# A change to a kernel

A Trainium2 kernel in raw Bass. Each change is traced through the code before it is run; then its result is given, and at the end why.

## The inputs

The reference program's inputs, by name, type and shape:

~~~text
x: float32 [32, 64, 128]
ctx_1024: float32 [32, 64, 128]
fside_Bx16xSxS2_0: float32 [32, 16, 64, 64]
L0_xattn_Wq1: float32 [16, 128, 8]
L0_xattn_Wk1: float32 [16, 128, 8]
L0_xattn_Wv1: float32 [16, 128, 8]
L0_xattn_Wq2: float32 [16, 128, 8]
L0_xattn_Wk2: float32 [16, 128, 8]
L0_xattn_Wv2: float32 [16, 128, 8]
L0_xattn_ln1_g: float32 [128]
L0_xattn_ln1_b: float32 [128]
L0_xattn_ln2_g: float32 [128]
L0_xattn_ln2_b: float32 [128]
L0_xattn_ln3_g: float32 [128]
L0_xattn_ln3_b: float32 [128]
L0_xattn_fc1_w: float32 [128, 128]
L0_xattn_fc1_b: float32 [128]
L0_xattn_fc2_w: float32 [128, 128]
L0_xattn_fc2_b: float32 [128]
L1_xattn_wq: float32 [128, 1024]
L1_xattn_bq: float32 [1024]
L1_xattn_wk: float32 [128, 1024]
L1_xattn_bk: float32 [1024]
L1_xattn_wv: float32 [128, 1024]
L1_xattn_bv: float32 [1024]
L1_xattn_wo: float32 [1024, 128]
L1_xattn_bo: float32 [128]
L1_xattn_ln_g: float32 [128]
L1_xattn_ln_b: float32 [128]
~~~

## The kernel

This version passes the check below. Parts that the changes do not touch are left out, as marked.

~~~python
from contextlib import ExitStack
import numpy as np
import concourse.bass as bass
from concourse import mybir
F32 = mybir.dt.float32
BF16 = mybir.dt.bfloat16
F32R = mybir.dt.float32r
ALU = mybir.AluOpType
ACT = mybir.ActivationFunctionType
AX = mybir.AxisListType
P = 128
B, S, D, H = 32, 64, 128, 16
PAIRS = B // 2
DK0 = D // H
DK1 = 64
HD = H * DK1
J = H // 2
HALF = H * S // 2
EPS0, EPS1 = 1e-5, 1e-6
BIG = -1e30
SLOT = 16
CONST = dict(ident=P, blockones=P, hmask=H, vmask=P, row1=1, power=1, eps0=1, eps1=1)
def constants():
    p = np.arange(P)
    c = {
        "ident": np.eye(P),
        "blockones": p[:, None] // S == p[None] // S,
        "hmask": p[:, None] // DK0 == np.arange(H)[None],
        "vmask": p[:, None] // S == (np.arange(P)[None] // DK0) % 2,
        "row1": p[:, None] % S + 1,
        "power": np.full((P, 1), -0.5),
        "eps0": np.full((P, 1), EPS0),
        "eps1": np.full((P, 1), EPS1),
    }
    return np.concatenate([c[k].astype(np.float32) for k in CONST], axis=1)
def bass_two_blocks(nc, consts, columns, x, xT, ctxn, ctxT, fs, Wq1, Wk1, Wv1, Wq2, Wk2, Wv2, fc1T, fc2T,
                    vecs, fc1b, wq, wk, wvT, wo, bq, bk, bv, out):
    with ExitStack() as stack:
        def sb(name, shape, dt=F32):
            return stack.enter_context(nc.sbuf_tensor(name, shape, dt))
        def ps(name):
            return stack.enter_context(nc.psum_tensor(name, [P, HALF], F32))
        def sem(name):
            return stack.enter_context(nc.semaphore(name))
        cst = sb("cst", [P, sum(CONST.values())])
        at, cut = {}, 0
        for k, w in CONST.items():
            at[k] = cst[:, cut:cut + w]
            cut += w
        ident = at["ident"]
        bones = sb("bones", [P, P], BF16)
        bigid = sb("bigid", [P, P], BF16)
        iota_f, iota = sb("iota_f", [P, S * H]), sb("iota", [P, S, H], BF16)
        W = {}
        for n in ("Wq1", "Wk1", "Wv1", "Wq2", "Wk2", "Wv2", "fc1T", "fc2T"):
            W[n] = sb(n + "_sb", [P, P])
        wq_sb, wk_sb = sb("wq_sb", [P, HD]), sb("wk_sb", [P, HD])
        wvT_sb, wo_sb = sb("wvT_sb", [P, J, D]), sb("wo_sb", [P, J, D])
        wvo_hi, wvo_lo = sb("wvo_hi", [P, 2, J, D], F32R), sb("wvo_lo", [P, 2, J, D], F32R)
        VEC = ("ln1_g", "ln1_b", "ln2_g", "ln2_b", "ln3_g", "ln3_b", "ln_g", "ln_b", "bo", "fc2_b")
        vec_sb = sb("vec_sb", [P, len(VEC), D])
        vec = {n: vec_sb[:, k, :] for k, n in enumerate(VEC)}
# ... lines 63 to 66 left out
        w_self, w_columns, w_block0, w_block1, w_fold = (
            sem(n) for n in ("w_self", "w_columns", "w_block0", "w_block1", "w_fold"))
        ready, zeroed = sem("ready"), sem("zeroed")
        bvo_ready, wvo_ready, wvo_high, wvo_split = (
            sem(n) for n in ("bvo_ready", "wvo_ready", "wvo_high", "wvo_split"))
        class Chain:
            pass
        def attention(name):
            a = Chain()
            a.E, a.X = ps(name + "_E"), ps(name + "_X")
            a.qk = sb(name + "_qk", [P, 2, P])
            a.kblk = sb(name + "_kblk", [P, H, P])
            a.q0 = sb(name + "_q0", [P, 2, H])
            a.nz = sb(name + "_nz", [P, H], BF16)
            a.thr = sb(name + "_thr", [P, H], BF16)
            a.lenpos = sb(name + "_lenpos", [P, H])
            a.mask = sb(name + "_mask", [P, S, H], BF16)
            a.mx = sb(name + "_mx", [P, H])
            a.S = sb(name + "_S", [P, H * S])
            a.V = sb(name + "_V", [P, 2, H, SLOT])
            a.PT = sb(name + "_PT", [P, H * S])
            a.zT = sb(name + "_zT", [P, 2, P])
            a.den = sb(name + "_den", [P, H])
            a.rd = sb(name + "_rd", [P, H])
            a.zn = sb(name + "_zn", [P, D])
            a.s_qkv = sem(name + "_qkv")
# ... lines 93 to 95 left out
            a.s_kblk = sem(name + "_kblk")
# ... lines 97 to 100 left out
            a.s_mask = sem(name + "_mask")
# ... lines 102 to 129 left out
        A, Bc = attention("A"), attention("B")
# ... lines 131 to 134 left out
        A.xT, A.xn, A.am = sb("A_xT", [P, P]), sb("A_xn", [P, D]), sb("A_am", [P, 1])
# ... lines 136 to 143 left out
        C = Chain()
        C.E, C.X = [ps("C_E0"), ps("C_E1")], [ps("C_X0"), ps("C_X1")]
# ... lines 146 to 153 left out
        C.s_cTl = sem("C_cTl")
        C.s_fl = sem("C_fl")
        C.s_k = sem("C_k")
        C.s_ks = sem("C_ks")
        C.s_kz = sem("C_kz")
        C.s_v = sem("C_v")
        C.s_vs = sem("C_vs")
        C.s_vz = sem("C_vz")
        C.s_chi = sem("C_chi")
        C.s_clo = sem("C_clo")
        C.s_x3t = sem("C_x3t")
        C.s_x3ts = sem("C_x3ts")
        C.s_x3r = sem("C_x3r")
        C.s_q = sem("C_q")
        C.s_qs = sem("C_qs")
        C.s_e = sem("C_e")
        C.s_s = sem("C_s")
        C.s_max = sem("C_max")
        C.s_sub = sem("C_sub")
        C.s_p = sem("C_p")
        C.s_den = sem("C_den")
        C.s_rd = sem("C_rd")
        C.s_nrm = sem("C_nrm")
        C.s_pt = sem("C_pt")
        C.s_pts = sem("C_pts")
        C.s_o = sem("C_o")
        s_st = sem("s_stored")
        passed, sp_passed = sem("passed"), sem("sp_passed")
        def first_pair(n):
            return isinstance(n, int) and n == 0
        def reused(n):
            return not isinstance(n, int) or n > 0
        def heads(ap):
            return ap.rearrange("p (h t) -> p h t", t=S)
        def run(steps):
            def body(i):
                for chain, step, ahead in ORDER:
                    fn = steps.get(chain + "." + step)
                    n = i + ahead
                    if fn and not (isinstance(n, int) and not 0 <= n < PAIRS):
                        fn(n)
            for i in range(-AHEAD, PAIRS):
                body(i)
        block = stack.enter_context(nc.Block())
        @block.sync
        def _(sp):
            def pair(ap, n):
                return ap[bass.ds(n * P, P), :]
            def load_x(n):
                if reused(n):
                    sp.wait_ge(A.s_qkv, n)
                sp.dma_start(A.xT[:], xT[:, bass.ds(n * P, P)]).then_inc(s_xTl, 16)
                if reused(n):
                    sp.wait_ge(L1.s_y, n)
                sp.dma_start(A.xn[:], pair(x, n)).then_inc(s_xnl, 16)
            def load_cn(n):
                if reused(n):
                    sp.wait_ge(s_cm, 3 * n)
                sp.dma_start(cn[:], pair(ctxn, n)).then_inc(s_cnl, 16)
            def load_c(n):
                if reused(n):
                    sp.wait_ge(C.s_v, 4 * n)
                    sp.sem_inc(sp_passed, 1)
                sp.dma_start(cT[:], ctxT[:, bass.ds(n * P, P)]).then_inc(C.s_cTl, 16)
            def load_f(n):
                if reused(n):
                    sp.wait_ge(C.s_s, 2 * n)
                sp.dma_start(f[:].rearrange("p h t -> p (h t)"), pair(fs, n)).then_inc(C.s_fl, 16)
            load_x(0)
            for n, ap in (("Wq1", Wq1), ("Wk1", Wk1), ("Wv1", Wv1)):
                sp.dma_start(W[n][:], ap).then_inc(w_self, 16)
            sp.dma_start(cst[:], consts).then_inc(w_self, 16)
            sp.dma_start(iota_f[:], columns.to_broadcast([P, S * H])).then_inc(w_columns, 16)
            for t, ap in ((wvT_sb, wvT), (wo_sb, wo)):
                sp.dma_start(t[:], ap.rearrange("(j p) d -> p j d", p=P)).then_inc(w_fold, 16)
            for n, ap in (("Wq2", Wq2), ("Wk2", Wk2), ("Wv2", Wv2), ("fc1T", fc1T), ("fc2T", fc2T)):
                sp.dma_start(W[n][:], ap).then_inc(w_block0, 16)
            sp.dma_start(vec_sb[:], vecs.rearrange("(o v) d -> o v d", o=1).to_broadcast([P, len(VEC), D])
                         ).then_inc(w_block0, 16)
            sp.dma_start(fc1b_sb[:], fc1b).then_inc(w_block0, 16)
            load_cn(0)
            for t, ap in ((bq_sb, bq), (bk_sb, bk), (bv_sb, bv)):
# ... lines 236 to 240 left out
            def next_pair(load):
                def step(n):
                    if isinstance(n, int) and n + 1 >= PAIRS:
                        return
                    load(n + 1)
                return step
            def kz(n):
                sp.wait_ge(C.s_ks, 2 * n + 2)
                if reused(n):
                    sp.wait_ge(C.s_e, 2 * n)
                if first_pair(n):
                    sp.wait_ge(zeroed, 1)
                for hl in range(2):
                    r = slice(64 * hl, 64 * hl + 64)
                    sp.dma_start(Kz[r, hl], kst[r]).then_inc(C.s_kz, 16)
            def vz(n):
                if reused(n):
                    sp.wait_ge(C.s_o, 2 * n)
                sp.wait_ge(C.s_vs, 4 * n + 4)
                for hl in range(2):
                    for b in range(2):
                        sp.dma_start(VW[S * hl:S * hl + S, b], vst[S * b:S * b + S, hl]).then_inc(C.s_vz, 16)
            def store(n):
                sp.wait_ge(L4.s_out, n + 1)
                sp.dma_start(pair(out, n), osb[:]).then_inc(s_st, 16)
# ... lines 266 to 269 left out
        def _(pe):
            mm, tr = nc.tensor.matmul, nc.tensor.transpose
            def fold_weights(part):
                if part == 0:
                    pe.wait_ge(w_fold, 16 * 2)
                hl, q = part // 2, part % 2
                r = slice(DK1 * hl, DK1 * hl + DK1)
                for j in range(4):
                    last = mm((C.X, C.E)[hl][q][:, j * P:(j + 1) * P], wvT_sb[r, 4 * q + j], wo_sb[r, 4 * q + j],
                              start=True, stop=True)
                last.then_inc(wvo_ready, 1)
            def qkv(a, wqkv, xq, xkv):
                def step(n):
                    if a is A:
                        pe.wait_ge(s_xTl, 16 * n + 16)
                        if reused(n):
                            pe.wait_ge(A.s_zn, 3 * n)
                    else:
                        pe.wait_ge(s_xts, n + 1)
                        if first_pair(n):
                            pe.wait_ge(w_block0, 16 * 10)
                    mm(a.X[:, 0:P], wqkv[0][:], xq, start=True, stop=True)
                    mm(a.X[:, P:2 * P], wqkv[1][:], xkv, start=True, stop=True)
                    for b in range(2):
                        for r in range(2):
                            last = mm(a.X[S * r:S * r + S, (2 + b) * P:(3 + b) * P], xkv[:, S * b:S * b + S],
                                      wqkv[2][:], start=True, stop=True)
                    last.then_inc(a.s_qkv, 1)
                return step
            def e0(a):
                def step(n):
                    pe.wait_ge(a.s_q0, 2 * n + 2)
                    if reused(n) and a is A:
                        pe.wait_ge(A.s_zts, n)
                    if reused(n) and a is Bc:
                        pe.wait_ge(s_ffn, n)
                    for b in range(2):
                        last = mm(a.E[S * b:S * b + S, 0:H], a.qk[:, 1, S * b:S * b + S], a.q0[:, b], start=True,
                                  stop=True)
                    last.then_inc(a.s_e0, 1)
                return step
            def cnt(a):
                def step(n):
                    pe.wait_ge(a.s_nz, n + 1)
                    mm(a.E[:, H:2 * H], bones[:], a.nz[:], start=True, stop=True).then_inc(a.s_cnt, 1)
                return step
            def energy(a, hf):
                def step(n):
                    pe.wait_ge(a.s_kblk, 2 * n + 1 + hf)
                    if hf == 0:
                        pe.wait_ge(a.s_thr, 2 * n + 2)
                    else:
                        pe.wait_ge(a.s_sub, 2 * n + 1)
                    for b in range(2):
                        mm(a.E[S * b:S * b + S, :], a.qk[:, 0, S * b:S * b + S],
                           a.kblk[:, 8 * hf:8 * hf + 8, S * b:S * b + S], start=True, stop=False,
                           skip_group_check=True)
                    pe.wait_ge(a.s_mask, n + 1)
                    mm(a.E[:, :], bigid[:], a.mask[:, :, 8 * hf:8 * hf + 8].rearrange("p t h -> p h t"),
                       start=False, stop=True, skip_group_check=True).then_inc(a.s_e, 1)
                    if a is A and first_pair(n):
                        fold_weights(hf)
                return step
            def pt(a, hf):
                def step(n):
                    pe.wait_ge(a.s_p, 2 * n + 1 + hf)
                    if hf == 0:
                        pe.wait_ge(a.s_v, 2 * n + 2)
                    else:
                        pe.wait_ge(a.s_pts, 2 * n + 1)
                    for j in range(4):
                        last = tr(a.X[:, j * P:(j + 1) * P], a.S[:, (4 * hf + j) * P:(4 * hf + j + 1) * P], ident)
                    last.then_inc(a.s_pt, 1)
                    if a is A and first_pair(n):
                        fold_weights(2 + hf)
                return step
            def pv(a, hf):
                def step(n):
                    pe.wait_ge(a.s_pts, 2 * n + 1 + hf)
                    pe.wait_ge(a.s_sub, 2 * n + 2)
                    for j in range(4 * hf, 4 * hf + 4):
                        for b in range(2):
                            q = 32 * (j % 4)
                            c = (j // 4) * P + S * b
                            last = mm(a.E[q:q + 32, c:c + S], a.V[:, b, 2 * j:2 * j + 2].rearrange("p a c -> p (a c)"),
                                      a.PT[:, j * P + S * b:j * P + S * b + S], start=True, stop=True)
                    last.then_inc(a.s_zt, 1)
                return step
            def z(a):
                def step(n):
                    pe.wait_ge(a.s_zts, n + 1)
                    for c in range(2):
                        last = tr(a.X[:, c * P:(c + 1) * P], a.zT[:, c], ident)
                    last.then_inc(a.s_z, 1)
                return step
            def b_tr(n):
                pe.wait_ge(s_cm, 3 * n + 3)
                if reused(n):
                    pe.wait_ge(Bc.s_zn, 3 * n)
                tr(Bc.X[:, 0:P], x1r[:, 0:D], ident)
                tr(Bc.X[:, P:2 * P], cm[:], ident).then_inc(s_xt, 1)
            def f1(n):
                pe.wait_ge(L2.s_out, n + 1)
                tr(Bc.E[:, 0:P], x2[:], ident).then_inc(s_f1, 1)
            def f2(n):
                pe.wait_ge(s_f1s, n + 1)
                mm(Bc.E[:, P:2 * P], W["fc1T"][:], x2T[:], start=True, stop=True).then_inc(s_f2, 1)
            def f3(n):
                pe.wait_ge(s_f2s, n + 1)
                mm(Bc.E[:, 2 * P:3 * P], hT[:], W["fc2T"][:], start=True, stop=True).then_inc(s_f3, 1)
            def c_k(g):
                def step(n):
                    if g == 0:
                        pe.wait_ge(C.s_cTl, 16 * n + 16)
                    if g == 0 and first_pair(n):
                        pe.wait_ge(w_block0, 16 * 10)
                        pe.wait_ge(wvo_split, 4)
                        for j in range(J):
                            last = mm(C.X[1][:, 0:D], bv_sb[:, j:j + 1].to_broadcast([P, P]), wo_sb[:, j],
                                      start=(j == 0), stop=(j == J - 1))
                        last.then_inc(bvo_ready, 1)
                        pe.wait_ge(w_block1, 16 * 2)
                    if reused(n):
                        pe.wait_ge(C.s_vs, 4 * n)
                    if g == 1:
                        pe.wait_ge(C.s_ks, 2 * n + 1)
                    for j in range(4):
                        c = (4 * g + j) * P
                        last = mm(C.X[0][:, j * P:(j + 1) * P], wk_sb[:, c:c + P], cT[:], start=True, stop=True)
                    last.then_inc(C.s_k, 1)
                return step
            def c_v(m):
                hl, q = m // 2, m % 2
                def step(n):
                    pe.wait_ge(C.s_clo, n + 1)
                    if m == 0:
                        pe.wait_ge(C.s_ks, 2 * n + 2)
                    else:
                        pe.wait_ge(C.s_vs, 4 * n + m)
                    hi, lo = (w[:, hl, 4 * q:4 * q + 4].rearrange("p j d -> p (j d)") for w in (wvo_hi, wvo_lo))
                    mm(C.X[0][:, :], cT_hi[:], hi, start=True, stop=False)
                    mm(C.X[0][:, :], cT_hi[:], lo, start=False, stop=False)
                    mm(C.X[0][:, :], cT_lo[:], hi, start=False, stop=True).then_inc(C.s_v, 1)
                return step
            def c_x3t(n):
                pe.wait_ge(L3.s_out, n + 1)
                if reused(n):
                    pe.wait_ge(C.s_pts, 2 * n)
                if first_pair(n):
                    pe.wait_ge(wvo_split, 4)
                tr(C.E[0][:, 0:P], h2[:], ident).then_inc(C.s_x3t, 1)
            def c_q(g):
                def step(n):
                    pe.wait_ge(C.s_x3ts, n + 1)
                    for j in range(4):
                        c = (4 * g + j) * P
                        last = mm(C.E[g][:, j * P:(j + 1) * P], wq_sb[:, c:c + P], x3T[:], start=True, stop=True)
                    last.then_inc(C.s_q, 1)
                return step
            def c_e(g):
                def step(n):
                    pe.wait_ge(C.s_qs, 2 * n + 1 + g)
                    if g == 0:
                        pe.wait_ge(C.s_kz, 32 * n + 32)
                    for j in range(4):
                        for b in range(2):
                            last = mm(C.E[g][S * b:S * b + S, j * P:(j + 1) * P], qT[:, 4 * g + j, S * b:S * b + S],
                                      Kz[:, :, 4 * g + j, S * b:S * b + S], start=True, stop=True)
                    last.then_inc(C.s_e, 1)
                return step
            def c_pt(g):
                def step(n):
                    pe.wait_ge(C.s_nrm, 2 * n + 1 + g)
                    for j in range(4):
                        c = (4 * g + j) * P
                        last = tr(C.E[g][:, j * P:(j + 1) * P], Pc[:, c:c + P], ident)
                    last.then_inc(C.s_pt, 1)
                return step
            def c_o(g):
                def step(n):
                    pe.wait_ge(C.s_pts, 2 * n + 1 + g)
                    if g == 0:
                        pe.wait_ge(C.s_vz, 64 * n + 64)
                        if reused(n):
                            pe.wait_ge(L4.s_y, n)
                        if first_pair(n):
                            pe.wait_ge(bvo_ready, 2)
                    for j in range(4 * g, 4 * g + 4):
                        for b in range(2):
                            c = j * P + S * b
                            last = mm(C.X[1][S * b:S * b + S, 0:D], PTc[:, c:c + S], VW[:, b, j],
                                      start=(j == 0), stop=(j == J - 1), skip_group_check=True)
                    last.then_inc(C.s_o, 1)
                return step
            steps = {"B.tr": b_tr, "B.f1": f1, "B.f2": f2, "B.f3": f3, "C.x3t": c_x3t,
                     "A.qkv": qkv(A, [W[n] for n in ("Wq1", "Wk1", "Wv1")], A.xT[:], A.xT[:]),
                     "B.qkv": qkv(Bc, [W[n] for n in ("Wq2", "Wk2", "Wv2")], xc[:, 0], xc[:, 1])}
            for g in range(2):
                steps |= {f"C.k_{g}": c_k(g), f"C.v_{g}": c_v(g), f"C.v_{g + 2}": c_v(g + 2),
                          f"C.q_{g}": c_q(g), f"C.e_{g}": c_e(g), f"C.pt_{g}": c_pt(g), f"C.o_{g}": c_o(g)}
            for nm, a in (("A", A), ("B", Bc)):
                steps |= {nm + ".e0": e0(a), nm + ".cnt": cnt(a), nm + ".e_0": energy(a, 0), nm + ".e_1": energy(a, 1),
                          nm + ".pt_0": pt(a, 0), nm + ".pt_1": pt(a, 1),
                          nm + ".pv_0": pv(a, 0), nm + ".pv_1": pv(a, 1), nm + ".z": z(a)}
            pe.wait_ge(w_self, 16 * 4)
            run(steps)
        @block.scalar
        def _(act):
            def copy_folded(part):
                act.wait_ge(wvo_ready, part + 1)
                hl, q = part // 2, part % 2
                act.copy(wvo_hi[:, hl, 4 * q:4 * q + 4].rearrange("p j d -> p (j d)"),
                         (C.X, C.E)[hl][q][:, :]).then_inc(wvo_high, 1)
            def qk(a):
                def step(n):
                    act.wait_ge(a.s_qkv, n + 1)
                    act.copy(a.qk[:].rearrange("p a c -> p (a c)"), a.X[:, 0:2 * P]).then_inc(a.s_qk, 1)
                return step
            def exp(a, hf):
                def step(n):
                    act.wait_ge(a.s_sub, 2 * n + 1 + hf)
                    v = a.S[:, hf * HALF:(hf + 1) * HALF]
                    act.activation(v, v, ACT.Exp, scale=float(DK0) ** -0.5).then_inc(a.s_p, 1)
                    if a is A and first_pair(n):
                        copy_folded(hf)
                return step
            def pts(a, hf):
                def step(n):
                    act.wait_ge(a.s_pt, 2 * n + 1 + hf)
                    act.copy(a.PT[:, hf * HALF:(hf + 1) * HALF], a.X[:, :]).then_inc(a.s_pts, 1)
                    if a is A and first_pair(n):
                        copy_folded(2 + hf)
                return step
            def zts(a):
                def step(n):
                    act.wait_ge(a.s_zt, 2 * n + 2)
                    act.copy(a.zT[:].rearrange("p a c -> p (a c)"), a.E[:, 0:2 * P]).then_inc(a.s_zts, 1)
                return step
            def h1c(n):
                act.wait_ge(L1.s_out, n + 1)
                act.wait_ge(s_m0, 2 * n + 2)
                if reused(n):
                    act.wait_ge(L2.s_y, n)
                act.copy(x1r[:], h1[:]).then_inc(s_h1c, 1)
            def xts(n):
                act.wait_ge(s_xt, n + 1)
                act.copy(xc[:].rearrange("p a c -> p (a c)"), Bc.X[:, 0:2 * P]).then_inc(s_xts, 1)
            def f1s(n):
                act.wait_ge(s_f1, n + 1)
                act.copy(x2T[:], Bc.E[:, 0:P]).then_inc(s_f1s, 1)
            def f2s(n):
                act.wait_ge(s_f2, n + 1)
                if first_pair(n):
                    act.wait_ge(w_block0, 16 * 10)
                act.activation(hT[:], Bc.E[:, P:2 * P], ACT.Relu, bias=fc1b_sb[:, 0:1]).then_inc(s_f2s, 1)
            def chi(n):
                act.wait_ge(C.s_cTl, 16 * n + 16)
                if reused(n):
                    act.wait_ge(C.s_v, 4 * n)
                act.copy(cT_hi[:], cT[:]).then_inc(C.s_chi, 1)
            def vs(m):
                hl, q = m // 2, m % 2
                def step(n):
                    act.wait_ge(C.s_v, 4 * n + 1 + m)
                    if m == 0 and reused(n):
                        act.wait_ge(C.s_vz, 64 * n)
                    act.copy(vst[:, hl, 4 * q:4 * q + 4].rearrange("p j d -> p (j d)"), C.X[0][:, :]
                             ).then_inc(C.s_vs, 1)
                return step
            def x3ts(n):
                act.wait_ge(C.s_x3t, n + 1)
                act.copy(x3T[:], C.E[0][:, 0:P]).then_inc(C.s_x3ts, 1)
            def qs(g):
                def step(n):
                    act.wait_ge(C.s_q, 2 * n + 1 + g)
                    for j in range(4):
                        last = act.activation(qT[:, 4 * g + j], C.E[g][:, j * P:(j + 1) * P], ACT.Identity,
                                              bias=bq8[:, 4 * g + j:4 * g + j + 1], scale=float(DK1) ** -0.5)
                    last.then_inc(C.s_qs, 1)
                return step
            def c_exp(g):
                def step(n):
                    act.wait_ge(C.s_sub, 2 * n + 1 + g)
                    act.activation(Pc[:, g * HALF:(g + 1) * HALF], Sc[:, g * HALF:(g + 1) * HALF],
                                   ACT.Exp).then_inc(C.s_p, 1)
                return step
            def c_pts(g):
                def step(n):
                    act.wait_ge(C.s_pt, 2 * n + 1 + g)
                    if reused(n):
                        act.wait_ge(C.s_o, 2 * n)
                    act.copy(PTc[:, g * HALF:(g + 1) * HALF], C.E[g][:, :]).then_inc(C.s_pts, 1)
                return step
            steps = {"B.h1c": h1c, "B.xts": xts, "B.f1s": f1s, "B.f2s": f2s, "C.x3ts": x3ts, "C.chi": chi}
# ... lines 564 to 571 left out
        def _(dve):
            tt, ts = dve.tensor_tensor, dve.tensor_scalar
            dve.memset(A.V[:], 0.0).then_inc(ready, 1)
            dve.memset(Bc.V[:], 0.0).then_inc(ready, 1)
            dve.wait_ge(w_self, 16 * 4)
            dve.wait_ge(ready, 2)
            for a in (A, Bc):
                dve.tensor_copy(a.V[:, :, :, DK0:DK0 + 1].rearrange("p b (j l) o -> p (b j) (l o)", l=2),
                                at["vmask"].rearrange("p (j l k) -> p j l k", l=2, k=DK0)[:, :, :, 0]
                                [:, 0:1].to_broadcast([P, 2 * J, 2]))
            dve.tensor_copy(bones[:], at["blockones"])
            ts(bigid[:], ident, BIG, None, ALU.mult)
            dve.wait_ge(w_columns, 16)
            dve.tensor_copy(iota[:].rearrange("p t h -> p (t h)"), iota_f[:]).then_inc(ready, 1)
            def split_folded():
                for hl in range(2):
                    for q in range(2):
                        dve.wait_ge(wvo_high, 2 * hl + q + 1)
                        hi, lo = (w[:, hl, 4 * q:4 * q + 4].rearrange("p j d -> p (j d)") for w in (wvo_hi, wvo_lo))
                        tt(lo, (C.X, C.E)[hl][q][:, :], hi, ALU.subtract).then_inc(wvo_split, 1)
            def q0(a):
                def step(n):
                    dve.wait_ge(a.s_qk, n + 1)
                    for b in range(2):
                        ts(a.q0[:, b], at["hmask"], a.qk[:, 0, S * b:S * b + 1], None, ALU.mult).then_inc(a.s_q0, 1)
                return step
            def v(a):
                def step(n):
                    dve.wait_ge(a.s_qk, n + 1)
                    for b in range(2):
                        tt(a.V[:, b, :, 0:DK0], a.X[:, (2 + b) * P:(3 + b) * P].rearrange("p (h k) -> p h k", k=DK0),
                           at["vmask"].rearrange("p (h k) -> p h k", k=DK0), ALU.mult).then_inc(a.s_v, 1)
                return step
            def nz(a):
                def step(n):
                    dve.wait_ge(a.s_e0, n + 1)
                    ts(a.nz[:], a.E[:, 0:H], 0.0, None, ALU.not_equal).then_inc(a.s_nz, 1)
                return step
            def thr(a, causal):
                def step(n):
                    dve.wait_ge(a.s_cnt, n + 1)
                    if causal:
                        ts(a.thr[:], a.E[:, H:2 * H], at["row1"], None, ALU.min).then_inc(a.s_thr, 1)
                    else:
                        dve.tensor_copy(a.thr[:], a.E[:, H:2 * H]).then_inc(a.s_thr, 1)
                    ts(a.lenpos[:], a.E[:, H:2 * H], 0.0, None, ALU.is_gt).then_inc(a.s_thr, 1)
                    dve.wait_ge(a.s_thr, 2 * n + 1)
                    if first_pair(n):
                        dve.wait_ge(ready, 3)
                    tt(a.mask[:], iota[:], a.thr[:].unsqueeze(1).to_broadcast([P, S, H]),
                       ALU.is_ge).then_inc(a.s_mask, 1)
                return step
            def maximum(a, hf):
                def step(n):
                    dve.wait_ge(a.s_e, 2 * n + 1 + hf)
                    m = a.mx[:, 8 * hf:8 * hf + 8]
                    dve.tensor_reduce(m, heads(a.E[:, :]), AX.X, ALU.max).then_inc(a.s_max, 1)
                return step
            def sub(a, hf):
                def step(n):
                    m = a.mx[:, 8 * hf:8 * hf + 8]
                    dve.wait_ge(a.s_max, 2 * n + 1 + hf)
                    tt(heads(a.S[:, hf * HALF:(hf + 1) * HALF]), heads(a.E[:, :]),
                       m.unsqueeze(2).to_broadcast([P, 8, S]), ALU.subtract).then_inc(a.s_sub, 1)
                return step
            def zn(a):
                def step(n):
                    dve.wait_ge(a.s_z, n + 1)
                    zv = a.X[:, 0:2 * P].rearrange("p (h c) -> p h c", c=SLOT)
                    tt(a.den[:], zv[:, :, DK0], a.lenpos[:], ALU.mult).then_inc(a.s_zn, 1)
                    dve.wait_ge(a.s_zn, 3 * n + 1)
                    dve.reciprocal(a.rd[:], a.den[:]).then_inc(a.s_zn, 1)
                    dve.wait_ge(a.s_zn, 3 * n + 2)
                    tt(a.zn[:].rearrange("p (h k) -> p h k", k=DK0), zv[:, :, 0:DK0],
                       a.rd[:].unsqueeze(2).to_broadcast([P, H, DK0]), ALU.mult).then_inc(a.s_zn, 1)
                return step
            def y(a, l, m, res):
                def step(n):
                    if a is Bc:
                        if reused(n):
                            dve.wait_ge(L3.s_y, n)
                        dve.tensor_copy(m0r[:], x1r[:, D:D + 1]).then_inc(s_m0r, 1)
                    dve.wait_ge(a.s_zn, 3 * n + 3)
                    dve.scalar_tensor_tensor(l.y[:], a.zn[:], m, res, ALU.mult, ALU.add).then_inc(l.s_y, 1)
                return step
            def stats(l):
                def step(n):
                    dve.wait_ge(l.s_y, n + 1)
                    dve.bn_stats(l.st[:], l.y[:]).then_inc(l.s_st, 1)
                    dve.wait_ge(l.s_st, 2 * n + 1)
                    dve.sem_inc(passed, 1)
                    dve.bn_aggr(l.mv[:], l.st[:]).then_inc(l.s_st, 1)
                return step
            def xh(l):
                def step(n):
                    dve.wait_ge(l.s_rstd, 2 * n + 2)
                    ts(l.xh[:], l.y[:], l.mv[:, 0:1], l.rstd[:, 0:1], ALU.subtract, ALU.mult).then_inc(l.s_xh, 1)
                    if l is L1 and first_pair(n):
                        split_folded()
                return step
            def m0(n):
                dve.wait_ge(s_xnl, 16 * n + 16)
                if reused(n):
                    dve.wait_ge(s_h1c, n)
                dve.tensor_reduce(A.am[:], A.xn[:], AX.X, ALU.max, apply_absolute_value=True).then_inc(s_m0, 1)
                dve.wait_ge(s_m0, 2 * n + 1)
                ts(h1[:, D:D + 1], A.am[:], 0.0, None, ALU.is_gt).then_inc(s_m0, 1)
# ... lines 679 to 696 left out
                def step(n):
                    if g == 0 and first_pair(n):
                        dve.wait_ge(w_block0, 16 * 10)
                        ts(bq8[:], bq_sb[:], float(DK1) ** -0.5, None, ALU.mult)
                        dve.wait_ge(bvo_ready, 1)
                        tt(obias[:], C.X[1][:, 0:D], vec["bo"], ALU.add).then_inc(bvo_ready, 1)
                    dve.wait_ge(C.s_k, 2 * n + 1 + g)
                    if reused(n):
                        dve.wait_ge(C.s_kz, 32 * n)
                    tt(kst[:, 4 * g:4 * g + 4], C.X[0][:, :].rearrange("p (j t) -> p j t", t=P),
                       bk_sb[:, 4 * g:4 * g + 4].unsqueeze(2).to_broadcast([P, 4, P]), ALU.add).then_inc(C.s_ks, 1)
                return step
            def fadd(g):
                def step(n):
                    dve.wait_ge(C.s_e, 2 * n + 1 + g)
                    if g == 0:
                        dve.wait_ge(C.s_fl, 16 * n + 16)
                    sc = Sc[:, g * HALF:(g + 1) * HALF]
                    dve.scalar_tensor_tensor(sc, f[:].rearrange("p h t -> p (h t)")[:, g * HALF:(g + 1) * HALF], 2.0,
                                             C.E[g][:, :], ALU.mult, ALU.add).then_inc(C.s_s, 1)
                return step
            def c_max(g):
                def step(n):
                    sc = Sc[:, g * HALF:(g + 1) * HALF]
                    dve.wait_ge(C.s_s, 2 * n + 1 + g)
                    dve.tensor_reduce(mxc[:, 8 * g:8 * g + 8], heads(sc), AX.X, ALU.max).then_inc(C.s_max, 1)
                return step
            def den(g):
                def step(n):
                    dve.wait_ge(C.s_p, 2 * n + 1 + g)
                    d = denc[:, 8 * g:8 * g + 8]
                    dve.tensor_reduce(d, heads(Pc[:, g * HALF:(g + 1) * HALF]), AX.X, ALU.add).then_inc(C.s_den, 1)
                    dve.wait_ge(C.s_den, 2 * n + 1 + g)
                    dve.reciprocal(rdc[:, 8 * g:8 * g + 8], d).then_inc(C.s_rd, 1)
                return step
            def nrm(g):
                def step(n):
                    dve.wait_ge(C.s_rd, 2 * n + 1 + g)
                    pr = heads(Pc[:, g * HALF:(g + 1) * HALF])
                    tt(pr, pr, rdc[:, 8 * g:8 * g + 8].unsqueeze(2).to_broadcast([P, 8, S]),
                       ALU.mult).then_inc(C.s_nrm, 1)
                return step
            def c_y(n):
                dve.wait_ge(C.s_o, 2 * n + 2)
                dve.wait_ge(C.s_x3r, n + 1)
                if reused(n):
                    dve.wait_ge(L4.s_xh, n)
                tt(L4.y[:], C.X[1][:, 0:D], x3r[:], ALU.add).then_inc(L4.s_y, 1)
            steps = {"A.m0": m0, "B.cm": b_cm, "B.y3": b_y3, "C.y": c_y,
                     "A.thr": thr(A, True), "B.thr": thr(Bc, False),
# ... lines 747 to 752 left out
                          nm + ".sub_0": sub(a, 0), nm + ".sub_1": sub(a, 1)}
            for g in range(2):
                steps |= {f"C.ks_{g}": ks(g), f"C.fadd_{g}": fadd(g), f"C.max_{g}": c_max(g), f"C.den_{g}": den(g),
                          f"C.nrm_{g}": nrm(g)}
            run(steps)
        @block.gpsimd
        def _(pool):
            tt, ts = pool.tensor_tensor, pool.tensor_scalar
            pool.memset(Kz[:], 0.0).then_inc(zeroed, 1)
            def kblk(a, hf):
                def step(n):
                    pool.wait_ge(a.s_qk, n + 1)
                    tt(a.kblk[:, 8 * hf:8 * hf + 8], a.qk[:, 1].unsqueeze(1).to_broadcast([P, 8, P]),
                       at["hmask"][:, 8 * hf:8 * hf + 8].unsqueeze(2).to_broadcast([P, 8, P]),
                       ALU.mult).then_inc(a.s_kblk, 1)
                return step
            def rstd(l):
                def step(n):
                    pool.wait_ge(l.s_st, 2 * n + 2)
                    tt(l.ve[:], l.mv[:, 1:2], at[l.eps], ALU.add).then_inc(l.s_rstd, 1)
                    pool.wait_ge(l.s_rstd, 2 * n + 1)
                    tt(l.rstd[:], l.ve[:], at["power"], ALU.pow).then_inc(l.s_rstd, 1)
                return step
            def gb(l, *free):
                def step(n):
                    if first_pair(n):
                        pool.wait_ge(w_block0, 16 * 10)
                    pool.wait_ge(l.s_xh, n + 1)
                    tt(l.xg[:], l.xh[:], l.g, ALU.mult).then_inc(l.s_xg, 1)
                    pool.wait_ge(l.s_xg, n + 1)
                    if reused(n):
                        for readers, per in free:
                            pool.wait_ge(readers, per * n)
                    tt(l.out, l.xg[:], l.b, ALU.add).then_inc(l.s_out, 1)
                return step
            def x3c(n):
                pool.wait_ge(L3.s_out, n + 1)
                if reused(n):
                    pool.wait_ge(L4.s_y, n)
                if first_pair(n):
                    pool.wait_ge(bvo_ready, 2)
                tt(x3r[:], h2[:], obias[:], ALU.add).then_inc(C.s_x3r, 1)
            def clo(n):
                pool.wait_ge(C.s_chi, n + 1)
                tt(cT_lo[:], cT[:], cT_hi[:], ALU.subtract).then_inc(C.s_clo, 1)
            def c_sub(g):
                def step(n):
                    pool.wait_ge(C.s_max, 2 * n + 1 + g)
                    v = heads(Sc[:, g * HALF:(g + 1) * HALF])
                    tt(v, v, mxc[:, 8 * g:8 * g + 8].unsqueeze(2).to_broadcast([P, 8, S]),
                       ALU.subtract).then_inc(C.s_sub, 1)
                return step
            steps = {"C.x3c": x3c, "C.clo": clo, "C.sub_0": c_sub(0), "C.sub_1": c_sub(1),
                     "A.kblk_0": kblk(A, 0), "A.kblk_1": kblk(A, 1), "B.kblk_0": kblk(Bc, 0), "B.kblk_1": kblk(Bc, 1),
                     "A.gb": gb(L1, (s_h1c, 1)),
                     "B.gb": gb(L2, (L3.s_y, 1)),
                     "B.3gb": gb(L3, (C.s_x3r, 1), (C.s_x3t, 1)),
                     "C.gb": gb(L4, (s_st, 16))}
            for k, l in (("A.", L1), ("B.", L2), ("B.3", L3), ("C.", L4)):
                steps[k + "rstd"] = rstd(l)
            pool.wait_ge(w_self, 16 * 4)
            run(steps)
TURN = """
A.sub_1+3 C.clo+2 C.chi+2 B.e_0+2 C.q_1+1 C.e_0+1 A.pts_0+3 B.pts_1+2 B.e_1+2 A.exp_1+3 C.max_1+1 C.ks_1+2
C.den_0+1 B.pt_0+2 B.zn+2 B.y+2 B.rstd+2 B.st+2 A.e_1+3 C.loadc+2 A.zn+3 C.e_1+1 C.exp_0+1 A.pt_0+3 B.zts+2
A.pts_1+3 B.pt_1+2 A.y+3 B.xh+2 C.k_1+2 C.vz+2 B.pv_0+2 A.st+3 B.pv_1+2 A.pt_1+3 C.nrm_0+1 C.loadf+1
C.exp_1+1 B.gb+2 A.zts+3 C.den_1+1 B.z+2 A.loadx+4 A.xh+3 A.q0+4 C.nrm_1+1 C.st+0 A.nz+4 B.cm+3 C.kz+3
C.vs_0+2 B.y3+2 B.3st+2 A.thr+4 B.3xh+2 A.pv_0+3 A.vz+4 A.rstd+3 A.pv_1+3 C.v_0+2 A.z+3 C.store+0 C.v_1+2
A.qkv+4 B.q0+3 C.v_2+2 B.f1+2 C.pt_0+1 A.gb+3 C.vs_1+2 B.f2+2 A.e0+4 C.xh+0 A.qk+4 B.f1s+2 A.m0+4 B.nz+3
A.kblk_0+4 C.v_3+2 B.f3+2 C.rstd+0 A.max_0+4 C.pt_1+1 B.thr+3 C.o_0+1 C.vs_2+2 A.cnt+4 B.tr+3 C.y+1 C.o_1+1
B.3rstd+2 C.ks_0+3 B.3gb+2 B.f2s+2 B.kblk_0+3 B.qkv+3 B.kblk_1+3 B.max_0+3 B.sub_0+3 C.pts_0+1 A.sub_0+4
B.vz+3 B.h1c+3 C.vs_3+2 A.kblk_1+4 C.fadd_0+2 C.gb+0 A.e_0+4 C.pts_1+1 B.xts+3 C.sub_0+2 B.qk+3 C.x3ts+2
B.max_1+3 B.sub_1+3 B.e0+3 C.x3c+2 C.qs_0+2 B.loadc+4 B.exp_0+3 A.exp_0+4 C.max_0+2 A.max_1+4 C.fadd_1+2
C.qs_1+2 B.pts_0+3 C.sub_1+2 C.x3t+2 C.k_0+3 B.cnt+3 B.exp_1+3 C.q_0+2
"""
ORDER = [(w[0], w[2:].split("+")[0], int(w.split("+")[1])) for w in TURN.split()]
AHEAD = max(k for _, _, k in ORDER)
_OUT = ((B, S, D), "float32")
def kernel(**inputs):
    import concourse.bacc as _bacc
    from concourse.bass_utils import run_bass_kernel_spmd as _run
    g = {k: np.asarray(v) for k, v in inputs.items()}
    L0 = {k[9:]: v for k, v in g.items() if k.startswith("L0_xattn_")}
    L1 = {k[9:]: v for k, v in g.items() if k.startswith("L1_xattn_")}
    T = B * S
    x, c, fs = g["x"], g["ctx_1024"], g["fside_Bx16xSxS2_0"]
    def col(v):
        return v.reshape(J, P).T
    arrays = {
        "consts": constants(),
        "columns": np.repeat(np.arange(S), H)[None].astype(np.float32),
        "x": x.reshape(T, D), "xT": x.reshape(T, D).T, "ctxn": c.reshape(T, D), "ctxT": c.reshape(T, D).T,
        "fs": fs.transpose(0, 2, 1, 3).reshape(T, H * S),
        **{n: L0[n].transpose(1, 0, 2).reshape(D, D) for n in ("Wq1", "Wk1", "Wv1", "Wq2", "Wk2", "Wv2")},
        "fc1T": L0["fc1_w"].T, "fc2T": L0["fc2_w"].T,
        "vecs": np.stack([L0["ln1_g"], L0["ln1_b"], L0["ln2_g"], L0["ln2_b"], L0["ln3_g"], L0["ln3_b"], L1["ln_g"],
                          L1["ln_b"], L1["bo"], L0["fc2_b"]]),
        "fc1b": L0["fc1_b"].reshape(D, 1),
        "wq": L1["wq"], "wk": L1["wk"], "wvT": L1["wv"].T, "wo": L1["wo"],
        "bq": col(L1["bq"]), "bk": col(L1["bk"]), "bv": col(L1["bv"]),
# ... lines 853 to 855 left out
    for name, a in arrays.items():
        a = np.ascontiguousarray(a)
        named[f"in_{name}"] = a
        args.append(nc.dram_tensor(f"in_{name}", a.shape, mybir.dt.from_np(a.dtype), kind="ExternalInput").ap())
    args.append(nc.dram_tensor("out_0", (T, D), F32, kind="ExternalOutput").ap())
# ... lines 861 to 864 left out
~~~

## The check

Each version is built for the chip and then run in the instruction-level simulator with its race detector on. The run must end, and the outputs must be finite and agree with the reference within bounds. A version can fail by a data race, a semaphore race, a deadlock, NaN or inf, wrong values, a read of memory that it has not written, or a refusal by the build. The simulator fills memory that was never written with NaN and refuses most reads of bytes that still belong to an earlier tile.

## Change 1, to the kernel above

~~~diff
--- before.py
+++ after.py
@@ -19,13 +19,14 @@
 EPS0, EPS1 = 1e-5, 1e-6
 BIG = -1e30
 SLOT = 16
-CONST = dict(ident=P, blockones=P, hmask=H, vmask=P, row1=1, power=1, eps0=1, eps1=1)
+CONST = dict(ident=P, blockones=P, hmask=H, rmask=H // 2, vmask=P, row1=1, power=1, eps0=1, eps1=1)
 def constants():
     p = np.arange(P)
     c = {
         "ident": np.eye(P),
         "blockones": p[:, None] // S == p[None] // S,
         "hmask": p[:, None] // DK0 == np.arange(H)[None],
+        "rmask": (p[:, None] % S) // DK0 == np.arange(H // 2)[None],
         "vmask": p[:, None] // S == (np.arange(P)[None] // DK0) % 2,
         "row1": p[:, None] % S + 1,
         "power": np.full((P, 1), -0.5),
@@ -50,7 +51,7 @@
         ident = at["ident"]
         bones = sb("bones", [P, P], BF16)
         bigid = sb("bigid", [P, P], BF16)
-        iota_f, iota = sb("iota_f", [P, S * H]), sb("iota", [P, S, H], BF16)
+        iota_f, iota = sb("iota_f", [P, S]), sb("iota", [P, S], BF16)
         W = {}
         for n in ("Wq1", "Wk1", "Wv1", "Wq2", "Wk2", "Wv2", "fc1T", "fc2T"):
             W[n] = sb(n + "_sb", [P, P])
@@ -75,12 +76,12 @@
             a = Chain()
             a.E, a.X = ps(name + "_E"), ps(name + "_X")
             a.qk = sb(name + "_qk", [P, 2, P])
-            a.kblk = sb(name + "_kblk", [P, H, P])
+            a.kblk = sb(name + "_kblk", [P, H // 2, P])
             a.q0 = sb(name + "_q0", [P, 2, H])
             a.nz = sb(name + "_nz", [P, H], BF16)
             a.thr = sb(name + "_thr", [P, H], BF16)
             a.lenpos = sb(name + "_lenpos", [P, H])
-            a.mask = sb(name + "_mask", [P, S, H], BF16)
+            a.mask = sb(name + "_mask", [P, H, S], BF16)
             a.mx = sb(name + "_mx", [P, H])
             a.S = sb(name + "_S", [P, H * S])
             a.V = sb(name + "_V", [P, 2, H, SLOT])
@@ -223,7 +224,7 @@
             for n, ap in (("Wq1", Wq1), ("Wk1", Wk1), ("Wv1", Wv1)):
                 sp.dma_start(W[n][:], ap).then_inc(w_self, 16)
             sp.dma_start(cst[:], consts).then_inc(w_self, 16)
-            sp.dma_start(iota_f[:], columns.to_broadcast([P, S * H])).then_inc(w_columns, 16)
+            sp.dma_start(iota_f[:], columns.to_broadcast([P, S])).then_inc(w_columns, 16)
             for t, ap in ((wvT_sb, wvT), (wo_sb, wo)):
                 sp.dma_start(t[:], ap.rearrange("(j p) d -> p j d", p=P)).then_inc(w_fold, 16)
             for n, ap in (("Wq2", Wq2), ("Wk2", Wk2), ("Wv2", Wv2), ("fc1T", fc1T), ("fc2T", fc2T)):
@@ -313,32 +314,30 @@
                     pe.wait_ge(a.s_nz, n + 1)
                     mm(a.E[:, H:2 * H], bones[:], a.nz[:], start=True, stop=True).then_inc(a.s_cnt, 1)
                 return step
-            def energy(a, hf):
-                def step(n):
-                    pe.wait_ge(a.s_kblk, 2 * n + 1 + hf)
-                    if hf == 0:
-                        pe.wait_ge(a.s_thr, 2 * n + 2)
-                    else:
-                        pe.wait_ge(a.s_sub, 2 * n + 1)
-                    for b in range(2):
-                        mm(a.E[S * b:S * b + S, :], a.qk[:, 0, S * b:S * b + S],
-                           a.kblk[:, 8 * hf:8 * hf + 8, S * b:S * b + S], start=True, stop=False,
-                           skip_group_check=True)
+            def energy(a):
+                def step(n):
+                    pe.wait_ge(a.s_kblk, n + 1)
+                    pe.wait_ge(a.s_thr, 2 * n + 2)
+                    pe.wait_ge(a.s_v, 2 * n + 2)
+                    for hf, bank in enumerate((a.E, a.X)):
+                        r = slice(S * hf, S * hf + S)
+                        for b in range(2):
+                            mm(bank[S * b:S * b + S, :], a.qk[r, 0, S * b:S * b + S], a.kblk[r, :, S * b:S * b + S],
+                               start=True, stop=False, skip_group_check=True)
                     pe.wait_ge(a.s_mask, n + 1)
-                    mm(a.E[:, :], bigid[:], a.mask[:, :, 8 * hf:8 * hf + 8].rearrange("p t h -> p h t"),
-                       start=False, stop=True, skip_group_check=True).then_inc(a.s_e, 1)
+                    for hf, bank in enumerate((a.E, a.X)):
+                        mm(bank[:, :], bigid[:], a.mask[:, 8 * hf:8 * hf + 8, :],
+                           start=False, stop=True, skip_group_check=True).then_inc(a.s_e, 1)
                     if a is A and first_pair(n):
-                        fold_weights(hf)
+                        fold_weights(0)
+                        fold_weights(1)
                 return step
             def pt(a, hf):
                 def step(n):
                     pe.wait_ge(a.s_p, 2 * n + 1 + hf)
-                    if hf == 0:
-                        pe.wait_ge(a.s_v, 2 * n + 2)
-                    else:
-                        pe.wait_ge(a.s_pts, 2 * n + 1)
+                    bank = (a.E, a.X)[hf]
                     for j in range(4):
-                        last = tr(a.X[:, j * P:(j + 1) * P], a.S[:, (4 * hf + j) * P:(4 * hf + j + 1) * P], ident)
+                        last = tr(bank[:, j * P:(j + 1) * P], a.S[:, (4 * hf + j) * P:(4 * hf + j + 1) * P], ident)
                     last.then_inc(a.s_pt, 1)
                     if a is A and first_pair(n):
                         fold_weights(2 + hf)
@@ -346,7 +345,6 @@
             def pv(a, hf):
                 def step(n):
                     pe.wait_ge(a.s_pts, 2 * n + 1 + hf)
-                    pe.wait_ge(a.s_sub, 2 * n + 2)
                     for j in range(4 * hf, 4 * hf + 4):
                         for b in range(2):
                             q = 32 * (j % 4)
@@ -468,7 +466,7 @@
                 steps |= {f"C.k_{g}": c_k(g), f"C.v_{g}": c_v(g), f"C.v_{g + 2}": c_v(g + 2),
                           f"C.q_{g}": c_q(g), f"C.e_{g}": c_e(g), f"C.pt_{g}": c_pt(g), f"C.o_{g}": c_o(g)}
             for nm, a in (("A", A), ("B", Bc)):
-                steps |= {nm + ".e0": e0(a), nm + ".cnt": cnt(a), nm + ".e_0": energy(a, 0), nm + ".e_1": energy(a, 1),
+                steps |= {nm + ".e0": e0(a), nm + ".cnt": cnt(a), nm + ".e": energy(a),
                           nm + ".pt_0": pt(a, 0), nm + ".pt_1": pt(a, 1),
                           nm + ".pv_0": pv(a, 0), nm + ".pv_1": pv(a, 1), nm + ".z": z(a)}
             pe.wait_ge(w_self, 16 * 4)
@@ -496,7 +494,7 @@
             def pts(a, hf):
                 def step(n):
                     act.wait_ge(a.s_pt, 2 * n + 1 + hf)
-                    act.copy(a.PT[:, hf * HALF:(hf + 1) * HALF], a.X[:, :]).then_inc(a.s_pts, 1)
+                    act.copy(a.PT[:, hf * HALF:(hf + 1) * HALF], (a.E, a.X)[hf][:, :]).then_inc(a.s_pts, 1)
                     if a is A and first_pair(n):
                         copy_folded(2 + hf)
                 return step
@@ -582,7 +580,7 @@
             dve.tensor_copy(bones[:], at["blockones"])
             ts(bigid[:], ident, BIG, None, ALU.mult)
             dve.wait_ge(w_columns, 16)
-            dve.tensor_copy(iota[:].rearrange("p t h -> p (t h)"), iota_f[:]).then_inc(ready, 1)
+            dve.tensor_copy(iota[:], iota_f[:]).then_inc(ready, 1)
             def split_folded():
                 for hl in range(2):
                     for q in range(2):
@@ -618,20 +616,20 @@
                     dve.wait_ge(a.s_thr, 2 * n + 1)
                     if first_pair(n):
                         dve.wait_ge(ready, 3)
-                    tt(a.mask[:], iota[:], a.thr[:].unsqueeze(1).to_broadcast([P, S, H]),
-                       ALU.is_ge).then_inc(a.s_mask, 1)
+                    tt(a.mask[:], iota[:].unsqueeze(1).to_broadcast([P, H, S]),
+                       a.thr[:].unsqueeze(2).to_broadcast([P, H, S]), ALU.is_ge).then_inc(a.s_mask, 1)
                 return step
             def maximum(a, hf):
                 def step(n):
                     dve.wait_ge(a.s_e, 2 * n + 1 + hf)
                     m = a.mx[:, 8 * hf:8 * hf + 8]
-                    dve.tensor_reduce(m, heads(a.E[:, :]), AX.X, ALU.max).then_inc(a.s_max, 1)
+                    dve.tensor_reduce(m, heads((a.E, a.X)[hf][:, :]), AX.X, ALU.max).then_inc(a.s_max, 1)
                 return step
             def sub(a, hf):
                 def step(n):
                     m = a.mx[:, 8 * hf:8 * hf + 8]
                     dve.wait_ge(a.s_max, 2 * n + 1 + hf)
-                    tt(heads(a.S[:, hf * HALF:(hf + 1) * HALF]), heads(a.E[:, :]),
+                    tt(heads(a.S[:, hf * HALF:(hf + 1) * HALF]), heads((a.E, a.X)[hf][:, :]),
                        m.unsqueeze(2).to_broadcast([P, 8, S]), ALU.subtract).then_inc(a.s_sub, 1)
                 return step
             def zn(a):
@@ -759,12 +757,13 @@
         def _(pool):
             tt, ts = pool.tensor_tensor, pool.tensor_scalar
             pool.memset(Kz[:], 0.0).then_inc(zeroed, 1)
-            def kblk(a, hf):
+            def kblk(a):
                 def step(n):
                     pool.wait_ge(a.s_qk, n + 1)
-                    tt(a.kblk[:, 8 * hf:8 * hf + 8], a.qk[:, 1].unsqueeze(1).to_broadcast([P, 8, P]),
-                       at["hmask"][:, 8 * hf:8 * hf + 8].unsqueeze(2).to_broadcast([P, 8, P]),
-                       ALU.mult).then_inc(a.s_kblk, 1)
+                    if reused(n):
+                        pool.wait_ge(a.s_e, 2 * n)
+                    tt(a.kblk[:], a.qk[:, 1].unsqueeze(1).to_broadcast([P, 8, P]),
+                       at["rmask"].unsqueeze(2).to_broadcast([P, 8, P]), ALU.mult).then_inc(a.s_kblk, 1)
                 return step
             def rstd(l):
                 def step(n):
@@ -803,7 +802,7 @@
                        ALU.subtract).then_inc(C.s_sub, 1)
                 return step
             steps = {"C.x3c": x3c, "C.clo": clo, "C.sub_0": c_sub(0), "C.sub_1": c_sub(1),
-                     "A.kblk_0": kblk(A, 0), "A.kblk_1": kblk(A, 1), "B.kblk_0": kblk(Bc, 0), "B.kblk_1": kblk(Bc, 1),
+                     "A.kblk": kblk(A), "B.kblk": kblk(Bc),
                      "A.gb": gb(L1, (s_h1c, 1)),
                      "B.gb": gb(L2, (L3.s_y, 1)),
                      "B.3gb": gb(L3, (C.s_x3r, 1), (C.s_x3t, 1)),
@@ -813,15 +812,15 @@
             pool.wait_ge(w_self, 16 * 4)
             run(steps)
 TURN = """
-A.sub_1+3 C.clo+2 C.chi+2 B.e_0+2 C.q_1+1 C.e_0+1 A.pts_0+3 B.pts_1+2 B.e_1+2 A.exp_1+3 C.max_1+1 C.ks_1+2
-C.den_0+1 B.pt_0+2 B.zn+2 B.y+2 B.rstd+2 B.st+2 A.e_1+3 C.loadc+2 A.zn+3 C.e_1+1 C.exp_0+1 A.pt_0+3 B.zts+2
+A.sub_1+3 C.clo+2 C.chi+2 B.e+2 C.q_1+1 C.e_0+1 A.pts_0+3 B.pts_1+2 A.exp_1+3 C.max_1+1 C.ks_1+2
+C.den_0+1 B.pt_0+2 B.zn+2 B.y+2 B.rstd+2 B.st+2 C.loadc+2 A.zn+3 C.e_1+1 C.exp_0+1 A.pt_0+3 B.zts+2
 A.pts_1+3 B.pt_1+2 A.y+3 B.xh+2 C.k_1+2 C.vz+2 B.pv_0+2 A.st+3 B.pv_1+2 A.pt_1+3 C.nrm_0+1 C.loadf+1
 C.exp_1+1 B.gb+2 A.zts+3 C.den_1+1 B.z+2 A.loadx+4 A.xh+3 A.q0+4 C.nrm_1+1 C.st+0 A.nz+4 B.cm+3 C.kz+3
 C.vs_0+2 B.y3+2 B.3st+2 A.thr+4 B.3xh+2 A.pv_0+3 A.vz+4 A.rstd+3 A.pv_1+3 C.v_0+2 A.z+3 C.store+0 C.v_1+2
-A.qkv+4 B.q0+3 C.v_2+2 B.f1+2 C.pt_0+1 A.gb+3 C.vs_1+2 B.f2+2 A.e0+4 C.xh+0 A.qk+4 B.f1s+2 A.m0+4 B.nz+3
-A.kblk_0+4 C.v_3+2 B.f3+2 C.rstd+0 A.max_0+4 C.pt_1+1 B.thr+3 C.o_0+1 C.vs_2+2 A.cnt+4 B.tr+3 C.y+1 C.o_1+1
-B.3rstd+2 C.ks_0+3 B.3gb+2 B.f2s+2 B.kblk_0+3 B.qkv+3 B.kblk_1+3 B.max_0+3 B.sub_0+3 C.pts_0+1 A.sub_0+4
-B.vz+3 B.h1c+3 C.vs_3+2 A.kblk_1+4 C.fadd_0+2 C.gb+0 A.e_0+4 C.pts_1+1 B.xts+3 C.sub_0+2 B.qk+3 C.x3ts+2
+A.qkv+4 B.q0+3 B.vz+3 C.v_2+2 B.f1+2 C.pt_0+1 A.gb+3 C.vs_1+2 B.f2+2 A.e0+4 C.xh+0 A.qk+4 B.f1s+2 A.m0+4 B.nz+3
+A.kblk+4 C.v_3+2 B.f3+2 C.rstd+0 A.max_0+4 C.pt_1+1 B.thr+3 C.o_0+1 C.vs_2+2 A.cnt+4 B.tr+3 C.y+1 C.o_1+1
+B.3rstd+2 C.ks_0+3 B.3gb+2 B.f2s+2 B.kblk+3 B.qkv+3 B.max_0+3 B.sub_0+3 C.pts_0+1 A.sub_0+4
+B.h1c+3 C.vs_3+2 C.fadd_0+2 C.gb+0 A.e+4 C.pts_1+1 B.xts+3 C.sub_0+2 B.qk+3 C.x3ts+2
 B.max_1+3 B.sub_1+3 B.e0+3 C.x3c+2 C.qs_0+2 B.loadc+4 B.exp_0+3 A.exp_0+4 C.max_0+2 A.max_1+4 C.fadd_1+2
 C.qs_1+2 B.pts_0+3 C.sub_1+2 C.x3t+2 C.k_0+3 B.cnt+3 B.exp_1+3 C.q_0+2
 """
@@ -840,7 +839,7 @@
         return v.reshape(J, P).T
     arrays = {
         "consts": constants(),
-        "columns": np.repeat(np.arange(S), H)[None].astype(np.float32),
+        "columns": np.arange(S)[None].astype(np.float32),
         "x": x.reshape(T, D), "xT": x.reshape(T, D).T, "ctxn": c.reshape(T, D), "ctxT": c.reshape(T, D).T,
         "fs": fs.transpose(0, 2, 1, 3).reshape(T, H * S),
         **{n: L0[n].transpose(1, 0, 2).reshape(D, D) for n in ("Wq1", "Wk1", "Wv1", "Wq2", "Wk2", "Wv2")},
~~~

### Trace

1. The hunks, in order.
 - `CONST` and `constants()` gain `rmask`, [128, 8], between `hmask` and `vmask`.
 - `iota_f` and `iota` shrink to [P, S]. `a.kblk` shrinks to [P, 8, P]. `a.mask` becomes [P, H, S].
 - The `iota_f` load becomes [P, S].
 - `energy(a)` now writes both halves in one step: half 0 in `a.E` from partitions 0-63, half 1 in `a.X` from partitions 64-127. It gains a wait on `s_v`, loses the wait on `s_sub`, and calls `fold_weights(0)` and `fold_weights(1)`.
 - `pt` uses bank E or X by half and loses its waits on `s_v` and `s_pts`. `pv` loses its wait on `s_sub`.
 - `pts`, `maximum` and `sub` read E or X by half. The mask operation is re-laid.
 - `kblk` is one step per pair with a wait on `s_e`. `TURN` gets `A.e`, `B.e`, `A.kblk`, `B.kblk`, and `B.vz+3` moves up. `columns` becomes `np.arange(S)[None]`.

2. Constants. `at` is cut in `CONST` order and `constants()` concatenates in `for k in CONST`, so the offsets agree: `rmask` is at columns 272-279 and `vmask` starts at 280. One load fills `cst`, and Pool waits `w_self, 16 * 4` before `run`. SBUF use falls on balance.

3. Arithmetic of the half split. `rmask[p, r]` is 1 where (p % 64)//8 == r. Partition 70 gives r = 0, and its head is 70//8 = 8 = 8*1 + 0. In `a.kblk[r, :, ...]` with rows 64-127, slot j therefore holds head 8 + j; with rows 0-63 it holds head j. The old full contraction had only zeros on the other 64 rows, so the sums match. Each output row has 8*64 = 512 fp32 columns, one bank.

4. Mask. Element [p, h, t] is `iota[t] >= thr[h]`, with `unsqueeze(1)` on iota and `unsqueeze(2)` on thr. The slice `a.mask[:, 8 * hf:8 * hf + 8, :]` is already in h, t order, which is what the old rearrange produced. Values 0-63 are exact in bf16. `columns` is (1, 64) and is broadcast to [P, 64], the size of `iota_f`.

5. Accumulation flags and row tiles. E gets start matmuls on partitions 0-63 and 64-127, then X the same, then the mask with `start=False` on all 128 partitions. Do the starts clear each other? The Trainium skill's PSUM page says a first matmul clears its bank over the 32-partition quadrants it writes; b=0 and b=1 cover different quadrants, and E and X are different banks. That page also forbids different row tiles from writing one bank at once. Here rows 0-63 write only E and rows 64-127 only X, and the mask matmul occupies all rows, so it overlaps the row group of the partial sums it follows. Start partitions 0 and 64 are legal tile positions.

6. Is X free when `energy` writes it? X holds q, k and v. ACT reads q and k in `qk`, which raises `s_qk`; `kblk` waits on that, and `energy` waits `s_kblk, n + 1`. DVE reads v in `v`, and `energy` waits `s_v, 2 * n + 2`, two increments per pair. Both readers are closed. For E, `s_thr, 2 * n + 2` follows both count reads, and `nz` feeds `cnt`.

7. Removed waits in `pt`. `pt(a, 0)` writes E after `s_p` 2n+1. That follows `exp` half 0, which waits on `sub_0`, which follows `max_0`: E's readers are finished. `pt(a, 1)` writes X after `s_p` 2n+2, hence after `sub_1`. Half 1 no longer reuses half 0's bank, so the `s_pts` wait has nothing left to guard.

8. Removed wait in `pv`. It writes E columns 0-255. `s_pts` 2n+1 means ACT has copied E out, and `sub_0` precedes that through `s_p`. `sub_1` reads X, which `pv` does not write. V is ordered through the `s_v` wait that PE made in `energy`. `z` writes X after `s_zts`, which follows `s_zt` 2n+2, `pv_1` and the half-1 copy out of X.

9. Next pair. For A, `qkv` waits `A.s_zn, 3 * n`; for B, `b_tr` waits `Bc.s_zn, 3 * n`. E is reopened by `e0` after `A.s_zts, n`, or after `s_ffn, n` for B. `s_ffn`'s increment is in an unprinted part, and that wait is unchanged. `kblk` waits `s_e, 2 * n`: for n = 1 that is 2, both halves of pair 0; for n = 15 it is 30. `qk`, `PT`, `S` and `mask` are rewritten only behind the same `s_zn` or `e0` chain.

10. Counts. `s_e` rises twice per pair, as `maximum` expects with 2n+1+hf. `s_kblk` rises once, and PE waits n+1. The step names `A.e`, `B.e`, `A.kblk`, `B.kblk` match `TURN`. The unprinted DVE map (lines 747-752) holds the `vz` names, which keep their spelling.

11. Can the new `s_v` wait deadlock? For B, DVE previously reached `B.vz+3` after `B.max_0+3`, which needs `B.e`; that order would be a cycle. The new `TURN` puts `B.vz+3` right behind `B.q0+3`, and both wait on the same `s_qk`, n+1, so no new blocking arises there. PE reaches `B.e` for that pair at the head of the next turn. For A, `A.vz+4` already precedes `A.max_0+4`, and its needed `A.qkv+4` precedes `A.e+4` on PE.

12. Can the new Pool wait deadlock? `A.kblk+4` in turn i needs `A.e` of pair i+3, issued in turn i-1. That needs DVE's `A.vz` of turn i-1, which sits behind `B.3xh+2`, fed by Pool's `B.3rstd+2` of turn i-1, already passed. `B.kblk+3` needs `B.e` of pair i+2, first on PE in turn i, fed by Pool and DVE steps of turn i-1. Neither loops back.

13. ACT order. `B.pts_0+3` precedes `B.exp_1+3`. `B.pt_0` needs only `s_p` 2n+1, and PE's predecessors `C.q_1` and `C.e_0` need `x3ts` and `qs_0`, which are earlier on ACT. `A.pts_0+3` precedes `A.exp_1+3`, and `A.pt_0` needs only `A.exp_0`. No cycle.

14. Pair 0 folding. `fold_weights(0)` fills C.X[0] and `fold_weights(1)` fills C.X[1], right after `A.e` at i = -4. The first chain-C PE step in X is `C.k_0` at i = -3, and it waits `wvo_split, 4`. `copy_folded(0)` may read C.X[0] while PE writes C.X[1], another bank. `wvo_ready` still counts parts in order.

15. Weighing. No fault followed from any step. The riskiest new access is the half-1 energy written over v in `a.X`; `pe.wait_ge(a.s_v, 2 * n + 2)` closes it, and the moved `B.vz+3` keeps that wait from locking DVE and PE. The forecast is a pass, with some doubt left for the unprinted step maps.

Verdict before the run: it passes the check (chance of passing: 90 in 100).

### Result

The version passed the check.

## Why change 1 passed

A near version deadlocked:

~~~text
DeadlockException: Deadlock detected!
simulate(): machine quiescent with 67 timeline(s) still parked — deadlock:
  core 0 I-3899: parked on SemWait { wait: SyncWait { sync_type: semaphore, id: 143, ant_name: Some("B_sub"), wait_mode: sem_ge_imm, wait_value: Some(1), wait_reg: None }, receive_overhead_ns: 8 }
  core 0 I-5067: parked on SemWait { wait: SyncWait { sync_type: semaphore, id: 141, ant_name: Some("B_e"), wait_mode: sem_ge_imm, wait_value: Some(1), wait_reg: None }, receive_overhead_ns: 7 }
[cut]
~~~

From that version to this one:

~~~diff
--- before.py
+++ after.py
@@ -818,8 +818,8 @@
 C.exp_1+1 B.gb+2 A.zts+3 C.den_1+1 B.z+2 A.loadx+4 A.xh+3 A.q0+4 C.nrm_1+1 C.st+0 A.nz+4 B.cm+3 C.kz+3
 C.vs_0+2 B.y3+2 B.3st+2 A.thr+4 B.3xh+2 A.pv_0+3 A.vz+4 A.rstd+3 A.pv_1+3 C.v_0+2 A.z+3 C.store+0 C.v_1+2
-A.qkv+4 B.q0+3 C.v_2+2 B.f1+2 C.pt_0+1 A.gb+3 C.vs_1+2 B.f2+2 A.e0+4 C.xh+0 A.qk+4 B.f1s+2 A.m0+4 B.nz+3
+A.qkv+4 B.q0+3 B.vz+3 C.v_2+2 B.f1+2 C.pt_0+1 A.gb+3 C.vs_1+2 B.f2+2 A.e0+4 C.xh+0 A.qk+4 B.f1s+2 A.m0+4 B.nz+3
 A.kblk+4 C.v_3+2 B.f3+2 C.rstd+0 A.max_0+4 C.pt_1+1 B.thr+3 C.o_0+1 C.vs_2+2 A.cnt+4 B.tr+3 C.y+1 C.o_1+1
 B.3rstd+2 C.ks_0+3 B.3gb+2 B.f2s+2 B.kblk+3 B.qkv+3 B.max_0+3 B.sub_0+3 C.pts_0+1 A.sub_0+4
-B.vz+3 B.h1c+3 C.vs_3+2 C.fadd_0+2 C.gb+0 A.e+4 C.pts_1+1 B.xts+3 C.sub_0+2 B.qk+3 C.x3ts+2
+B.h1c+3 C.vs_3+2 C.fadd_0+2 C.gb+0 A.e+4 C.pts_1+1 B.xts+3 C.sub_0+2 B.qk+3 C.x3ts+2
 B.max_1+3 B.sub_1+3 B.e0+3 C.x3c+2 C.qs_0+2 B.loadc+4 B.exp_0+3 A.exp_0+4 C.max_0+2 A.max_1+4 C.fadd_1+2
 C.qs_1+2 B.pts_0+3 C.sub_1+2 C.x3t+2 C.k_0+3 B.cnt+3 B.exp_1+3 C.q_0+2
~~~

Deciding rule, from the code: each engine runs its steps in `ORDER`, and a blocked wait holds every later step on that engine. `energy` now overwrites `a.X`, where v lies, so PE first needs `pe.wait_ge(a.s_v, 2 * n + 2)`. For pair 0 that is 2, met only by DVE's two increments in `v`.

The near version put `B.vz+3` behind `B.max_0+3` and `B.sub_0+3` on DVE. `maximum` waits `a.s_e` for 1, which `B.e` supplies, and `B.e` waits for `B.vz`: a cycle. The message fits. The wait on `B_e` for 1 is likely DVE's `B.max_0`, and the wait on `B_sub` for 1 likely ACT's `B.exp_0`; other parked waits are cut.

This version places `B.vz+3` directly after `B.q0+3`. Both wait `a.s_qk` for n + 1, so the move adds no later dependency, and v is read before DVE blocks on `B.max_0`. Chain A already had `A.vz+4` before `A.max_0+4`.

The kernel before the change could keep vz late, because its `energy` wrote only E and only `pt` half 0 waited on `s_v`.

The trace in hindsight. The forecast was right. Step 11 decided it: it named the cycle through `B.max_0`, `B.e` and `B.vz` that the near version's message then showed. Step 6 gives the reason that the wait must exist. Recounting the `rmask` columns (272-279), the 512 output columns, the `s_e` values 2 and 30, and the turns in steps 12 and 14 finds no error. Step 9 left the increment of `s_ffn` open and step 10 the `vz` map, both in left-out lines; the pass settles them for the simulator only. The row-tile reading in step 5 rests on the Trainium skill's PSUM page; no chip run is shown.

To carry over. When a producer gains a wait on another engine's step, check that this step comes, in that engine's own order, before any step that waits on the producer's result. Do this for every chain sharing the code, since here A was already ordered and B was not.
